# A change to a kernel

A Trainium2 kernel in Tile. Each change is traced through the code before it is run; then its result is given, and at the end why.

## The inputs

The reference program's inputs, by name, type and shape:

~~~text
x: float32 [16, 1024, 256]
adj: int32 [1024, 1024]
L0_gnn_mlp1_w: float32 [256, 512]
L0_gnn_mlp1_b: float32 [512]
L0_gnn_mlp2_w: float32 [512, 256]
L0_gnn_mlp2_b: float32 [256]
L0_gnn_W_fc: float32 [512, 512]
L0_gnn_a_fc: float32 [1024, 1]
L0_gnn_W_hand: float32 [256, 256]
L0_gnn_a_hand: float32 [512, 1]
L1_gnn_W: float32 [256, 256]
L1_gnn_a: float32 [512, 1]
~~~

## The kernel

This version passes the check below. Parts that the changes do not touch are left out, as marked.

~~~python
from contextlib import ExitStack
import concourse.bass as bass
import concourse.tile as tile
from concourse import mybir
from concourse._compat import with_exitstack
from concourse.masks import make_identity
F32 = mybir.dt.float32
BF16 = mybir.dt.bfloat16
I32 = mybir.dt.int32
U8 = mybir.dt.uint8
AF = mybir.ActivationFunctionType
OP = mybir.AluOpType
AX = mybir.AxisListType
PSUM = bass.MemoryType.PSUM
P = 128
HALF = 512
BIG = 1.0e30
# ... lines 18 to 25 stand in the diff
    H = w1.shape[1]
    NT = N // P
    FC = F // P
    HC = H // P
    NH = N // HALF
    TH = HALF // P
    const = ctx.enter_context(tc.tile_pool(name="const", bufs=1))
    big = ctx.enter_context(tc.tile_pool(name="big", bufs=1))
    work = ctx.enter_context(tc.tile_pool(name="work", bufs=2))
    small = ctx.enter_context(tc.tile_pool(name="small", bufs=3))
    psum = ctx.enter_context(tc.tile_pool(name="psum", bufs=1, space=PSUM))
    def mm_psum(name):
        return psum.tile([P, HALF], F32, tag="mm", name=name, bufs=4)
    def tr_psum(name):
        return psum.tile([P, HALF], F32, tag="tr", name=name, bufs=2)
    def bc_psum(name):
        return psum.tile([P, NH, HALF], F32, tag="bc", name=name, bufs=1)
    def load_x(b):
        xt = big.tile([P, NT, F], F32, tag="x", name=f"x_{b}", bufs=2)
        nc.sync.dma_start(xt, x[b].rearrange("(t p) f -> p t f", p=P))
        return xt
    x_next = load_x(0)
    ident = const.tile([P, P], F32, name="ident")
    make_identity(nc, ident)
    ident16 = const.tile([P, P], BF16, name="ident16")
    nc.vector.tensor_copy(ident16, ident)
    ones = const.tile([P, 1], F32, name="ones")
    nc.vector.memset(ones, 1.0)
    power = const.tile([P, NT], F32, name="power")
    nc.vector.memset(power, -0.5)
    neg1 = const.tile([P, 1], F32, name="neg1")
    nc.vector.memset(neg1, -1.0)
    w1_sb = const.tile([P, FC, H], F32, name="w1_sb")
    nc.sync.dma_start(w1_sb, w1.rearrange("(c p) h -> p c h", p=P))
    b1_sb = const.tile([P, HC], F32, name="b1_sb")
    nc.sync.dma_start(b1_sb, b1.rearrange("(c p) -> p c", p=P))
    b2_sb = const.tile([P, FC], F32, name="b2_sb")
    nc.sync.dma_start(b2_sb, b2.rearrange("(c p) -> p c", p=P))
    def broadcast_rows(src, n):
        return bass.AP(tensor=src.tensor, offset=src.offset, ap=[[0, P], [1, n]])
    def attention_weight(src, vec, kc, fo, parts, first, name):
        per = fo // parts
        t = const.tile([P, kc, parts, per + first], F32, name=name)
        for g in range(parts):
            nc.sync.dma_start(
                t[:, :, g, first:],
                src[:, g * per:(g + 1) * per].rearrange("(c p) f -> p c f", p=P))
        a_bc = big.tile([P, 2, fo], F32, tag="hnat", name=name + "_a", bufs=1)
        nc.sync.dma_start(a_bc.rearrange("p s f -> p (s f)"), broadcast_rows(vec, 2 * fo))
        for s in range(2):
            col = t[:, :, s, 0] if parts == 2 else t[:, :, 0, s]
            for c in range(kc):
                acc = small.tile([P, 2], F32, tag="wacc", name="wacc")
                for g in range(parts):
                    junk = work.tile([P, HALF], F32, tag="w", name="wjunk")
                    nc.vector.scalar_tensor_tensor(
                        junk[:, :per], t[:, c, g, first:], 1.0,
                        a_bc[:, s, g * per:(g + 1) * per], op0=OP.mult, op1=OP.mult,
                        accum_out=acc[:, g:g + 1])
                if parts == 2:
                    nc.vector.tensor_add(col[:, c:c + 1], acc[:, 0:1], acc[:, 1:2])
                else:
                    nc.vector.tensor_copy(col[:, c:c + 1], acc[:, 0:1])
        return t
    wfc_sb = attention_weight(w_fc, a_fc, HC, H, 2, 1, "wfc_sb")
    w2_sb = const.tile([P, HC, F], F32, name="w2_sb")
    nc.sync.dma_start(w2_sb, w2.rearrange("(c p) o -> p c o", p=P))
    wh_sb = attention_weight(w_hand, a_hand, FC, F, 1, 2, "wh_sb")
    wl_sb = attention_weight(w_l1, a_l1, FC, F, 1, 2, "wl_sb")
    valid = [const.tile([P, NT, N], U8, name=f"valid{k}") for k in range(2)]
    masked = [const.tile([P, NT, N], U8, name=f"masked{k}") for k in range(2)]
    empty = [const.tile([P, NT], F32, name=f"empty{k}") for k in range(2)]
    def build_masks(t):
        for h in range(NH):
            a_t = work.tile([P, HALF], I32, tag="w", name="adj_t")
            nc.sync.dma_start(a_t, adj[t * P:(t + 1) * P, h * HALF:(h + 1) * HALF])
            for k, cmp in enumerate((OP.is_gt, OP.not_equal)):
                nc.vector.tensor_scalar(valid[k][:, t, h * HALF:(h + 1) * HALF], a_t, 0.0, None,
                                        op0=cmp)
        for k in range(2):
            some = small.tile([P, 1], F32, tag="some", name="some")
            nc.vector.tensor_reduce(some, valid[k][:, t, :], AX.X, OP.max)
            nc.vector.tensor_scalar(empty[k][:, t:t + 1], some, 1.0, BIG, op0=OP.subtract,
                                    op1=OP.mult)
            miss = work.tile([P, N], BF16, tag="e1", name="miss")
            nc.vector.tensor_scalar(miss, valid[k][:, t, :], 0.0, some, op0=OP.is_equal,
                                    op1=OP.mult)
            pt = psum.tile([P, NT, P], BF16, tag="tr", name="mask_ps", bufs=2)
            for j in range(NT):
                nc.tensor.transpose(pt[:, j, :], miss[:, j * P:(j + 1) * P], ident16)
            nc.vector.tensor_copy(masked[k][:, :, t * P:(t + 1) * P], pt)
    def norm_transpose(xt, b, which):
        stats = small.tile([P, NT, nc.vector.BN_STATS_DIM], F32, tag="stats", name="stats")
        mv = small.tile([P, NT, nc.vector.BN_AGGR_DIM], F32, tag="mv", name="mv")
# ... lines 120 to 122 left out
        rstd = small.tile([P, NT], F32, tag="rstd", name="rstd")
        nc.gpsimd.tensor_scalar_add(rstd, mv[:, :, 1], EPS)
        nc.gpsimd.tensor_tensor(rstd, rstd, power, OP.pow)
        hT = big.tile([P, FC, N], F32, tag="hT", name=f"hT{which}_{b}", bufs=2)
# ... lines 127 to 130 left out
                hn = work.tile([P, F], F32, tag="hn", name=f"hn{which}_{b}_{t}")
# ... lines 132 to 138 left out
    def row_broadcast(dst, col):
        for u in range(len(col)):
            nc.tensor.transpose(dst[:, u * P:(u + 1) * P], col[u].to_broadcast([P, P]), ident)
    def cols(t2d, first=0, n=None):
        n = t2d.shape[1] if n is None else n
        return [t2d[:, first + u:first + u + 1] for u in range(n)]
    def dense_attention(h_nat, b, resT):
        f1, f2 = h_nat[:, :, 0, 0], h_nat[:, :, 1, 0]
        r2 = bc_psum(f"r2d_{b}")
        row_broadcast(r2.rearrange("p a n -> p (a n)"),
                      [h_nat[:, t, 1, 0:1] for t in range(NT)])
        top = small.tile([P, 3], F32, tag="top", name=f"top_{b}")
# ... lines 151 to 153 left out
        bd = small.tile([P, 2, NT], F32, tag="bd", name=f"bd_{b}")
# ... lines 155 to 159 left out
        nc.vector.scalar_tensor_tensor(m, s, SLOPE_A, s, op0=OP.mult, op1=OP.max)
# ... lines 161 to 168 left out
            rows = work.tile([P, 2, HALF], F32, tag="rows", name=f"rowsd_{b}_{h}")
            nc.scalar.copy(rows, rows_ps)
            att = []
            part = work.tile([P, HALF], F32, tag="part", name=f"part_{b}_{h}", bufs=1)
# ... lines 173 to 175 left out
                a_t = big.tile([P, HALF], F32, tag="att", name=f"attd_{b}_{h}_{j}", bufs=16)
# ... lines 177 to 195 left out
            rec = small.tile([P, TH], F32, tag="rec", name=f"rec_{b}_{h}")
# ... lines 197 to 205 left out
                hp = work.tile([P, HALF], F32, tag="e1", name=f"hp_{b}_{h}_{c}")
                nc.vector.tensor_mul(hp, accs[c], inv)
                e = work.tile([P, HALF], F32, tag="e2", name=f"e_{b}_{h}_{c}")
# ... lines 209 to 213 left out
    def project(hT, w_sb, kc, name):
        t_out = big.tile([P, NT, 2 + F + 1], F32, tag="hm", name=name, bufs=1)
        nc.gpsimd.memset(t_out[:, :, 2 + F:], 1.0)
        for t in range(NT):
            ps = mm_psum(f"{name}_{t}")
            for c in range(kc):
                nc.tensor.matmul(ps[:, :2 + F], lhsT=hT[:, c, t * P:(t + 1) * P],
                                 rhs=w_sb[:, c, 0, :], start=(c == 0), stop=(c == kc - 1))
            nc.scalar.copy(t_out[:, t, :2 + F], ps[:, :2 + F])
        return t_out
    def masked_attention(hm, k, slope, name, finish):
        f1, f2 = hm[:, :, 0], hm[:, :, 1]
        r2 = bc_psum(f"r2_{name}")
# ... lines 227 to 232 left out
        nc.scalar.activation(g, r2f, AF.Identity, bias=lift[:, 1:2])
        mx = small.tile([P, NT], F32, tag="mx", name=f"mx_{name}")
        for t in range(NT):
            junk = work.tile([P, N], BF16, tag="junk", name=f"junk_{name}_{t}", bufs=1)
# ... lines 237 to 242 left out
        nc.vector.scalar_tensor_tensor(m, s, slope, s, op0=OP.mult, op1=OP.max)
# ... lines 244 to 252 left out
            rows = work.tile([P, 2, HALF], F32, tag="rows", name=f"rows_{name}_{h}")
# ... lines 254 to 258 left out
                a_t = big.tile([P, HALF], F32, tag="att", name=f"att_{name}_{h}_{j}", bufs=16)
# ... lines 260 to 271 left out
    def mlp1(hT, b):
        resT = big.tile([P, HC, N], F32, tag="resT", name=f"resT_{b}", bufs=1)
        for h in range(NH):
            for c in range(HC):
                ps = mm_psum(f"m1_{b}_{h}_{c}")
                for kc in range(FC):
                    nc.tensor.matmul(ps, lhsT=w1_sb[:, kc, c * P:(c + 1) * P],
                                     rhs=hT[:, kc, h * HALF:(h + 1) * HALF],
                                     start=(kc == 0), stop=(kc == FC - 1))
                nc.scalar.activation(resT[:, c, h * HALF:(h + 1) * HALF], ps, AF.Relu,
                                     bias=b1_sb[:, c:c + 1])
        return resT
    def fc_tile(b):
        return big.tile([P, NT, 2, F + 1], F32, tag="hnat", name=f"hnat_{b}", bufs=1)
    def project_fc(resT, h_nat, b, tiles):
        for t in tiles:
            for g in range(2):
                ps = mm_psum(f"h_{b}_{t}_{g}")
                for kc in range(HC):
                    nc.tensor.matmul(ps[:, :F + 1], lhsT=resT[:, kc, t * P:(t + 1) * P],
                                     rhs=wfc_sb[:, kc, g, :], start=(kc == 0), stop=(kc == HC - 1))
                nc.scalar.copy(h_nat[:, t, g, :], ps[:, :F + 1])
    def mlp2(resT, b):
        oT = big.tile([P, FC, N], F32, tag="hT", name=f"oT_{b}", bufs=2)
        for h in range(NH):
            for c in range(FC):
                ps = mm_psum(f"m2_{b}_{h}_{c}")
                for kc in range(HC):
                    nc.tensor.matmul(ps, lhsT=w2_sb[:, kc, c * P:(c + 1) * P],
                                     rhs=resT[:, kc, h * HALF:(h + 1) * HALF],
                                     start=(kc == 0), stop=(kc == HC - 1))
                nc.scalar.activation(oT[:, c, h * HALF:(h + 1) * HALF], ps, AF.Relu,
                                     bias=b2_sb[:, c:c + 1])
        hm = project(oT, wh_sb, FC, f"hm0_{b}")
        o_nat = big.tile([P, NT, F], F32, tag="onat", name=f"onat_{b}", bufs=1)
        for q in range(NT // 2):
            ps = tr_psum(f"on_{b}_{q}")
            for u in range(2):
                for c in range(FC):
                    t = 2 * q + u
                    nc.tensor.transpose(ps[:, u * F + c * P:u * F + (c + 1) * P],
                                        oT[:, c, t * P:(t + 1) * P], ident)
            nc.scalar.activation(o_nat[:, 2 * q:2 * q + 2, :],
                                 ps.rearrange("p (u f) -> p u f", u=2), AF.Identity, bias=neg1)
        return hm, o_nat
    def finish_gnn0(xt, o_nat, b):
        def finish(t, ps):
            rec = small.tile([P, 1], F32, tag="rec1", name=f"rec0_{b}_{t}")
            nc.vector.reciprocal(rec, ps[:, F:F + 1])
            e = work.tile([P, F], F32, tag="e2", name=f"e0_{b}_{t}")
            nc.vector.tensor_scalar(e, ps[:, :F], rec, 0.0, op0=OP.mult, op1=OP.min)
            pos = work.tile([P, F], F32, tag="e1", name=f"pos_{b}_{t}")
            nc.scalar.activation(pos, ps[:, :F], AF.Relu, scale=rec)
            nc.scalar.activation(e, e, AF.Exp)
            nc.scalar.activation(e, e, AF.Exp, bias=neg1)
            nc.gpsimd.tensor_add(pos, pos, o_nat[:, t, :])
            nc.gpsimd.tensor_add(e, e, pos)
            nc.vector.scalar_tensor_tensor(xt[:, t, :], e, 0.0, xt[:, t, :], op0=OP.max, op1=OP.add)
        return finish
    def finish_gnn1(xt, b):
        def finish(t, ps):
            rec = small.tile([P, 1], F32, tag="rec1", name=f"rec1_{b}_{t}")
            nc.vector.reciprocal(rec, ps[:, F:F + 1])
            r = work.tile([P, F], F32, tag="e1", name=f"r_{b}_{t}")
            nc.scalar.activation(r, ps[:, :F], AF.Relu, scale=rec)
            nc.gpsimd.tensor_add(xt[:, t, :], xt[:, t, :], r)
            if t % TH == TH - 1:
                t0 = t - TH + 1
                nc.sync.dma_start(out[b, t0 * P:(t + 1) * P, :].rearrange("(t p) f -> p t f", p=P),
                                  xt[:, t0:t + 1, :])
        return finish
    resT = mlp1(norm_transpose(x_next, 0, 0), 0)
    h_nat = fc_tile(0)
    project_fc(resT, h_nat, 0, range(NT))
    for b in range(NB):
        xt, more = x_next, b + 1 < NB
        if more:
            x_next = load_x(b + 1)
        dense_attention(h_nat, b, resT)
        if b == 0:
            for t in range(NT):
                build_masks(t)
        hm, o_nat = mlp2(resT, b)
        if more:
            resT = mlp1(norm_transpose(x_next, b + 1, 0), b + 1)
        masked_attention(hm, 0, SLOPE_A, f"a_{b}", finish_gnn0(xt, o_nat, b))
        if more:
            h_nat = fc_tile(b + 1)
            project_fc(resT, h_nat, b + 1, range(NT // 2))
        hm = project(norm_transpose(xt, b, 1), wl_sb, FC, f"hm1_{b}")
# ... lines 362 to 367 stand in the diff
    import numpy as _np
    import concourse.bacc as _bacc
    from concourse.bass_utils import run_bass_kernel_spmd as _run
    nc = _bacc.Bacc("TRN2", target_bir_lowering=False, num_devices=1)
    arrays, args = {}, []
    for name in _INS:
        a = _np.ascontiguousarray(inputs[name])
        arrays[f"in_{name}_dram"] = a
        args.append(nc.dram_tensor(f"in_{name}_dram", a.shape, mybir.dt.from_np(a.dtype),
                                   kind="ExternalInput").ap())
    args.append(nc.dram_tensor("out_0_dram", inputs['x'].shape, F32, kind="ExternalOutput").ap())
    with tile.TileContext(nc) as tc:
        two_layer_gat(tc, *args)
    r = _run(nc, [arrays], core_ids=[0])
    return r.results[0]["out_0_dram"]
~~~

## The check

Each version is built for the chip and then run in the instruction-level simulator with its race detector on. The run must end, and the outputs must be finite and agree with the reference within bounds. A version can fail by a data race, a semaphore race, a deadlock, NaN or inf, wrong values, a read of memory that it has not written, or a refusal by the build. The simulator fills memory that was never written with NaN and refuses most reads of bytes that still belong to an earlier tile. Tile gives a tile its slot at its first write; tiles of one tag take their slots in the order in which the code first writes them, while other ready work may be reordered; a deadlock over slots is found when the kernel is built.

## Change 1, to the kernel above

~~~diff
--- before.py
+++ after.py
@@ -18,8 +18,595 @@
 EPS = 1e-5
 SLOPE_A = 0.2
 SLOPE_B = 0.01
+from functools import partial
+SPREAD = 60.0
+W_MIN = 1.0e-27
+D_MIN = 1.0e-7
 @with_exitstack
-def two_layer_gat(ctx: ExitStack, tc: tile.TileContext, x, adj, w1, b1, w2, b2, w_fc, a_fc,
+def fast_path(ctx: ExitStack, tc: tile.TileContext, alarm, x, adj, w1, b1, w2, b2, w_fc, a_fc,
+              w_hand, a_hand, w_l1, a_l1, out):
+    nc = tc.nc
+    NB, N, F = x.shape
+    H = w1.shape[1]
+    NT = N // P
+    FC = F // P
+    HC = H // P
+    NH = N // HALF
+    TH = HALF // P
+    R = H + 2
+    K = H + 1
+    const = ctx.enter_context(tc.tile_pool(name="const", bufs=1))
+    big = ctx.enter_context(tc.tile_pool(name="big", bufs=1))
+    work = ctx.enter_context(tc.tile_pool(name="work", bufs=2))
+    small = ctx.enter_context(tc.tile_pool(name="small", bufs=3))
+    psum = ctx.enter_context(tc.tile_pool(name="psum", bufs=1, space=PSUM))
+    dram = ctx.enter_context(tc.tile_pool(name="dram", bufs=1, space=bass.MemoryType.DRAM))
+    def mm_psum(name):
+        return psum.tile([P, HALF], F32, tag="mm", name=name, bufs=4)
+    def tr_psum(name):
+        return psum.tile([P, HALF], F32, tag="tr", name=name, bufs=2)
+    def bc_psum(name):
+        return psum.tile([P, NH * HALF], F32, tag="bc", name=name, bufs=1)
+    def load_x(b, name):
+        xt = big.tile([P, NT, F], F32, tag="x", name=f"{name}_{b}", bufs=2)
+        nc.sync.dma_start(xt, x[b].rearrange("(t p) f -> p t f", p=P))
+        return xt
+    x_first = load_x(0, "xn")
+    ident = const.tile([P, P], F32, name="ident")
+    make_identity(nc, ident)
+    ident16 = const.tile([P, P], BF16, name="ident16")
+    nc.vector.tensor_copy(ident16, ident)
+    power = const.tile([P, NT], F32, name="power")
+    nc.vector.memset(power, -0.5)
+    neg1 = const.tile([P, 1], F32, name="neg1")
+    nc.vector.memset(neg1, -1.0)
+    upto = const.tile([P, P], F32, name="upto")
+    nc.gpsimd.memset(upto, 1.0)
+    nc.gpsimd.affine_select(out=upto, in_=upto, pattern=[[1, P]], compare_op=OP.is_ge, fill=0.0,
+                            base=0, channel_multiplier=-1)
+    after = const.tile([P, P], F32, name="after")
+    nc.vector.tensor_scalar(after, upto, -1.0, 1.0, op0=OP.mult, op1=OP.add)
+    w1_sb = const.tile([P, FC, H], F32, name="w1_sb")
+    nc.sync.dma_start(w1_sb, w1.rearrange("(c p) h -> p c h", p=P))
+    b1_sb = const.tile([P, HC], F32, name="b1_sb")
+    nc.sync.dma_start(b1_sb, b1.rearrange("(c p) -> p c", p=P))
+    b2_sb = const.tile([P, FC], F32, name="b2_sb")
+    nc.sync.dma_start(b2_sb, b2.rearrange("(c p) -> p c", p=P))
+    def broadcast_rows(src, n):
+        return bass.AP(tensor=src.tensor, offset=src.offset, ap=[[0, P], [1, n]])
+    def attention_weight(src, vec, kc, fo, parts, name):
+        per = fo // parts
+        extra = 2 // parts
+        lo = 0 if parts == 2 else extra
+        t = const.tile([P, kc, parts, per + extra], F32, name=name)
+        for g in range(parts):
+            nc.sync.dma_start(
+                t[:, :, g, lo:lo + per],
+                src[:, g * per:(g + 1) * per].rearrange("(c p) f -> p c f", p=P))
+        a_bc = big.tile([P, 2, fo], F32, tag="seq", name=name + "_a", bufs=2)
+        nc.sync.dma_start(a_bc.rearrange("p s f -> p (s f)"), broadcast_rows(vec, 2 * fo))
+        for s in range(2):
+            col = t[:, :, s, per] if parts == 2 else t[:, :, 0, s]
+            for c in range(kc):
+                acc = small.tile([P, 2], F32, tag="wacc", name="wacc")
+                for g in range(parts):
+                    junk = work.tile([P, HALF], F32, tag="e1", name="wjunk")
+                    nc.vector.scalar_tensor_tensor(
+                        junk[:, :per], t[:, c, g, lo:lo + per], 1.0,
+                        a_bc[:, s, g * per:(g + 1) * per], op0=OP.mult, op1=OP.mult,
+                        accum_out=acc[:, g:g + 1])
+                if parts == 2:
+                    nc.vector.tensor_add(col[:, c:c + 1], acc[:, 0:1], acc[:, 1:2])
+                else:
+                    nc.vector.tensor_copy(col[:, c:c + 1], acc[:, 0:1])
+        return t
+    wfc_sb = attention_weight(w_fc, a_fc, HC, H, 2, "wfc_sb")
+    w2_sb = const.tile([P, HC, F], F32, name="w2_sb")
+    nc.sync.dma_start(w2_sb, w2.rearrange("(c p) o -> p c o", p=P))
+    wh_sb = attention_weight(w_hand, a_hand, FC, F, 1, "wh_sb")
+    wl_sb = attention_weight(w_l1, a_l1, FC, F, 1, "wl_sb")
+    sorted_d = [dram.tile([N, R], F32, name=f"sorted{k}") for k in range(2)]
+    fine_d = [dram.tile([N + 1, 2 * K], F32, name=f"fine{k}") for k in range(2)]
+    coarse_d = [dram.tile([P + 1, 2 * K], F32, name=f"coarse{k}") for k in range(2)]
+    zero = work.tile([1, K], F32, tag="carry", name="zero", bufs=2)
+    nc.vector.memset(zero, 0.0)
+    for k in range(2):
+        for s in range(2):
+            nc.sync.dma_start(fine_d[k][N:N + 1, s * K:(s + 1) * K], zero)
+            nc.sync.dma_start(coarse_d[k][s * P:s * P + 1, s * K:(s + 1) * K], zero)
+    edge = const.tile([P, NT, N], U8, name="edge")
+    trouble = const.tile([P, 2], F32, name="trouble")
+    nc.vector.memset(trouble, 0.0)
+    def build_masks(t):
+        valid = work.tile([P, N], BF16, tag="e1", name="valid")
+        low = small.tile([P, NH + 1], F32, tag="low", name="low")
+        for h in range(NH):
+            a_t = work.tile([P, HALF], I32, tag="e2", name="adj_t")
+            nc.sync.dma_start(a_t, adj[t * P:(t + 1) * P, h * HALF:(h + 1) * HALF])
+            nc.vector.tensor_scalar(valid[:, h * HALF:(h + 1) * HALF], a_t, 0.0, None, op0=OP.is_gt)
+            nc.vector.tensor_reduce(low[:, h:h + 1], a_t, AX.X, OP.min)
+        nc.vector.tensor_reduce(low[:, NH:], valid, AX.X, OP.max)
+        nc.vector.tensor_scalar(low[:, NH:], low[:, NH:], 0.5, None, op0=OP.subtract)
+        none = small.tile([P, 1], F32, tag="none", name="none")
+        nc.vector.tensor_scalar(none, low[:, NH:], 0.0, None, op0=OP.is_lt)
+        nc.vector.tensor_scalar(valid, valid, none, None, op0=OP.max)
+        bad = small.tile([P, NH + 1], F32, tag="bad", name="bad")
+        nc.vector.tensor_scalar(bad, low, 0.0, None, op0=OP.is_lt)
+        for h in range(NH + 1):
+            nc.vector.tensor_max(trouble[:, 0:1], trouble[:, 0:1], bad[:, h:h + 1])
+        pt = psum.tile([P, NT, P], BF16, tag="tr", name="mask_ps", bufs=2)
+        for j in range(NT):
+            nc.tensor.transpose(pt[:, j, :], valid[:, j * P:(j + 1) * P], ident16)
+        nc.vector.tensor_copy(edge[:, :, t * P:(t + 1) * P], pt)
+    table = []
+    def at(lo, hi, steps):
+        for i, step in enumerate(steps):
+            table.append((lo + (hi - lo) * i / len(steps), len(table), step))
+    def cols(t2d, first=0, n=None):
+        n = t2d.shape[1] if n is None else n
+        return [t2d[:, first + u:first + u + 1] for u in range(n)]
+    def row_broadcast(dst, col):
+        for u in range(len(col)):
+            nc.tensor.transpose(dst[:, u * P:(u + 1) * P], col[u].to_broadcast([P, P]), ident)
+    class Norm:
+        def __init__(self, get_x, b, which):
+            self.get_x, self.name = get_x, f"{which}_{b}"
+            self.mv = self.hT = None
+        def stats(self, t):
+            if self.mv is None:
+                self.mv = small.tile([P, NT, nc.vector.BN_AGGR_DIM], F32, tag="mv",
+                                     name=f"mv{self.name}")
+                self.rstd = small.tile([P, NT], F32, tag="rstd", name=f"rstd{self.name}")
+            st = small.tile([P, nc.vector.BN_STATS_DIM], F32, tag="stats", name="stats")
+            nc.vector.bn_stats(st, self.get_x()[:, t, :])
+            nc.vector.bn_aggr(self.mv[:, t, :], st)
+        def root(self, h):
+            r = self.rstd[:, h * TH:(h + 1) * TH]
+            nc.gpsimd.tensor_scalar_add(r, self.mv[:, h * TH:(h + 1) * TH, 1], EPS)
+            nc.gpsimd.tensor_tensor(r, r, power[:, :TH], OP.pow)
+        def turn(self, t):
+            h, u = divmod(t, TH)
+            if self.hT is None:
+                self.hT = big.tile([P, FC, N], F32, tag="hT", name=f"hT{self.name}", bufs=2)
+            if u == 0:
+                self.ps = [tr_psum(f"nt{self.name}_{h}_{c}") for c in range(FC)]
+            hn = work.tile([P, F], F32, tag="hn", name=f"hn{self.name}_{t}")
+            nc.vector.tensor_scalar(hn, self.get_x()[:, t, :], self.mv[:, t, 0:1],
+                                    self.rstd[:, t:t + 1], op0=OP.subtract, op1=OP.mult)
+            for c in range(FC):
+                nc.tensor.transpose(self.ps[c][:, u * P:(u + 1) * P], hn[:, c * P:(c + 1) * P],
+                                    ident)
+            if u == TH - 1:
+                for c in range(FC):
+                    nc.scalar.activation(self.hT[:, c, h * HALF:(h + 1) * HALF], self.ps[c],
+                                         AF.Relu)
+        def stats_steps(self, h):
+            return [partial(self.stats, t) for t in half(h)] + [partial(self.root, h)]
+        def turn_steps(self, h):
+            return [partial(self.turn, t) for t in half(h)]
+    def half(h):
+        return range(h * TH, (h + 1) * TH)
+    class Masked:
+        def __init__(self, get_hT, w_sb, slope, b, which):
+            self.get_hT, self.w_sb, self.slope, self.name = get_hT, w_sb, slope, f"{which}_{b}"
+            self.hm = None
+            self.att = {}
+            self.out = {}
+        def project(self, t):
+            if self.hm is None:
+                self.hm = big.tile([P, NT, 2 + F + 1], F32, tag="hm", name=f"hm{self.name}",
+                                   bufs=1)
+                nc.gpsimd.memset(self.hm[:, :, 2 + F:], 1.0)
+            ps = mm_psum(f"p{self.name}_{t}")
+            hT = self.get_hT()
+            for c in range(FC):
+                nc.tensor.matmul(ps[:, :2 + F], lhsT=hT[:, c, t * P:(t + 1) * P],
+                                 rhs=self.w_sb[:, c, 0, :], start=(c == 0), stop=(c == FC - 1))
+            nc.scalar.copy(self.hm[:, t, :2 + F], ps[:, :2 + F])
+        def extremes(self):
+            f2 = self.hm[:, :, 1]
+            self.ext = small.tile([P, 2], F32, tag="ext", name=f"ext{self.name}")
+            nc.vector.tensor_reduce(self.ext[:, 0:1], f2, AX.X, OP.max)
+            nc.vector.tensor_reduce(self.ext[:, 1:2], f2, AX.X, OP.min)
+        def vectors(self):
+            slope = self.slope
+            f1, f2 = self.hm[:, :, 0], self.hm[:, :, 1]
+            ext_ps = tr_psum(f"extps{self.name}")
+            row_broadcast(ext_ps[:, :2 * P], cols(self.ext))
+            top = small.tile([P, 4], F32, tag="top", name=f"top{self.name}")
+            nc.vector.tensor_reduce(top[:, 0:1], ext_ps[:, :P], AX.X, OP.max)
+            nc.vector.tensor_reduce(top[:, 1:2], ext_ps[:, P:2 * P], AX.X, OP.min)
+            g = small.tile([P, NT], F32, tag="g", name=f"g{self.name}")
+            nc.vector.tensor_scalar(g, f1, top[:, 0:1], 0.0, op0=OP.add, op1=OP.max)
+            nc.vector.tensor_scalar(top[:, 2:3], top[:, 0:1], slope - 1.0, None, op0=OP.mult)
+            nc.vector.tensor_scalar(top[:, 3:4], top[:, 0:1], -slope, None, op0=OP.mult)
+            nc.vector.scalar_tensor_tensor(trouble[:, 1:2], top[:, 0:1], top[:, 1:2],
+                                           trouble[:, 1:2], op0=OP.subtract, op1=OP.max)
+            self.qwd = qwd = small.tile([P, 3, NT], F32, tag="qwd", name=f"qwd{self.name}")
+            nc.scalar.activation(qwd[:, 0, :], g, AF.Exp, scale=slope - 1.0)
+            nc.scalar.activation(qwd[:, 1, :], f2, AF.Exp, bias=top[:, 2:3], scale=1.0 - slope)
+            nc.scalar.activation(qwd[:, 2, :], f2, AF.Exp, bias=top[:, 3:4], scale=slope)
+            nc.vector.tensor_scalar_max(qwd[:, 1, :], qwd[:, 1, :], W_MIN)
+            nc.vector.tensor_scalar_max(qwd[:, 2, :], qwd[:, 2, :], D_MIN)
+        def row(self):
+            rows_ps = bc_psum(f"rowsps{self.name}")
+            row_broadcast(rows_ps, cols(self.qwd[:, 0, :]))
+            self.rows = work.tile([P, N], F32, tag="rows", name=f"rows{self.name}")
+            nc.scalar.copy(self.rows, rows_ps)
+        def scale(self, j):
+            nc.scalar.activation(self.hm[:, j, 2:], self.hm[:, j, 2:], AF.Copy,
+                                 scale=self.qwd[:, 2, j:j + 1])
+        def weight(self, h, j):
+            a_t = big.tile([P, HALF], F32, tag="att", name=f"att{self.name}_{h}_{j}", bufs=12)
+            nc.vector.scalar_tensor_tensor(a_t, self.rows[:, h * HALF:(h + 1) * HALF],
+                                           self.qwd[:, 1, j:j + 1],
+                                           edge[:, j, h * HALF:(h + 1) * HALF], op0=OP.max,
+                                           op1=OP.mult)
+            self.att[h, j] = a_t
+        def product(self, t):
+            h, u = divmod(t, TH)
+            ps = self.out[t] = mm_psum(f"o{self.name}_{t}")
+            for j in range(NT):
+                nc.tensor.matmul(ps[:, :F + 1], lhsT=self.att[h, j][:, u * P:(u + 1) * P],
+                                 rhs=self.hm[:, j, 2:], start=(j == 0), stop=(j == NT - 1))
+    class Gnn0(Masked):
+        def finish(self, t, o_nat):
+            ps, name = self.out[t], f"{self.name}_{t}"
+            rec = small.tile([P, 1], F32, tag="rec1", name=f"rec{name}")
+            nc.vector.reciprocal(rec, ps[:, F:F + 1])
+            e = self.e = work.tile([P, F], F32, tag="e2", name=f"e{name}")
+            nc.vector.tensor_scalar(e, ps[:, :F], rec, 0.0, op0=OP.mult, op1=OP.min)
+            pos = work.tile([P, F], F32, tag="e1", name=f"pos{name}")
+            nc.scalar.activation(pos, ps[:, :F], AF.Relu, scale=rec)
+            nc.scalar.activation(e, e, AF.Exp)
+            nc.scalar.activation(e, e, AF.Exp, bias=neg1)
+            nc.gpsimd.tensor_add(pos, pos, o_nat[:, t, :])
+            nc.gpsimd.tensor_add(e, e, pos)
+            self.out[t] = e
+        def update(self, t, xt):
+            nc.vector.scalar_tensor_tensor(xt[:, t, :], self.out[t], 0.0, xt[:, t, :], op0=OP.max,
+                                           op1=OP.add)
+    class Gnn1(Masked):
+        def finish(self, t, xt, b):
+            ps = self.out[t]
+            rec = small.tile([P, 1], F32, tag="rec1", name=f"rec{self.name}_{t}")
+            nc.vector.reciprocal(rec, ps[:, F:F + 1])
+            r = work.tile([P, F], F32, tag="e1", name=f"r{self.name}_{t}")
+            nc.scalar.activation(r, ps[:, :F], AF.Relu, scale=rec)
+            nc.gpsimd.tensor_add(xt[:, t, :], xt[:, t, :], r)
+        def store(self, h, xt, b):
+            nc.sync.dma_start(out[b, h * HALF:(h + 1) * HALF, :].rearrange("(t p) f -> p t f", p=P),
+                              xt[:, h * TH:(h + 1) * TH, :])
+    class Dense:
+        def __init__(self, b):
+            self.b = b
+            self.resT = self.h_nat = self.oT = self.o_nat = None
+            self.hps = {}
+            self.got = {}
+        def mlp1(self, h, c, hT):
+            if self.resT is None:
+                self.resT = big.tile([P, HC, N], F32, tag="resT", name=f"resT_{self.b}", bufs=2)
+            ps = mm_psum(f"m1_{self.b}_{h}_{c}")
+            for kc in range(FC):
+                nc.tensor.matmul(ps, lhsT=w1_sb[:, kc, c * P:(c + 1) * P],
+                                 rhs=hT[:, kc, h * HALF:(h + 1) * HALF],
+                                 start=(kc == 0), stop=(kc == FC - 1))
+            nc.scalar.activation(self.resT[:, c, h * HALF:(h + 1) * HALF], ps, AF.Relu,
+                                 bias=b1_sb[:, c:c + 1])
+        def project(self, t, g):
+            if self.h_nat is None:
+                self.h_nat = big.tile([P, NT, 2, F + 1], F32, tag="seq", name=f"hnat_{self.b}",
+                                      bufs=2)
+                self.fs = small.tile([P, 2, NT], F32, tag="fs", name=f"fs_{self.b}")
+            ps = mm_psum(f"h_{self.b}_{t}_{g}")
+            for kc in range(HC):
+                nc.tensor.matmul(ps[:, :F + 1], lhsT=self.resT[:, kc, t * P:(t + 1) * P],
+                                 rhs=wfc_sb[:, kc, g, :], start=(kc == 0), stop=(kc == HC - 1))
+            nc.scalar.copy(self.h_nat[:, t, g, :], ps[:, :F + 1])
+            if g == 0:
+                nc.gpsimd.tensor_copy(self.fs[:, 0, t:t + 1], self.h_nat[:, t, 0, F:])
+                nc.gpsimd.memset(self.h_nat[:, t, 0, F:], 1.0)
+        def row(self):
+            b = self.b
+            nc.vector.tensor_copy(self.fs[:, 1, :], self.h_nat[:, :, 1, F])
+            ext = small.tile([P, 1], F32, tag="ext", name=f"extd_{b}")
+            nc.vector.tensor_reduce(ext, self.fs[:, 1, :], AX.X, OP.max)
+            r2_ps = bc_psum(f"r2ps_{b}")
+            row_broadcast(r2_ps, cols(self.fs[:, 1, :]))
+            self.r2 = work.tile([P, N], F32, tag="rows", name=f"r2_{b}")
+            nc.scalar.copy(self.r2, r2_ps)
+            ext_ps = tr_psum(f"extdps_{b}")
+            row_broadcast(ext_ps[:, :P], [ext])
+            self.top = small.tile([P, 3], F32, tag="topd", name=f"topd_{b}")
+            nc.vector.tensor_reduce(self.top[:, 0:1], ext_ps[:, :P], AX.X, OP.max)
+            nc.vector.tensor_scalar(self.top[:, 1:2], self.top[:, 0:1], -1.0, None, op0=OP.mult)
+            nc.vector.tensor_scalar(self.top[:, 2:3], self.top[:, 0:1], -SLOPE_A, None,
+                                    op0=OP.mult)
+            self.ranks = small.tile([P, 3, NT], F32, tag="rank", name=f"rank_{b}")
+            nc.gpsimd.memset(self.ranks[:, 0, :], 0.0)
+            self.place = small.tile([P, NT], I32, tag="place", name=f"place_{b}")
+        def rank(self, t):
+            r2, rank = self.r2, self.ranks
+            s = self.fs[:, 1, t:t + 1]
+            junk = work.tile([P, N], U8, tag="junk", name=f"junk_{self.b}_{t}", bufs=1)
+            if t:
+                nc.vector.tensor_scalar(junk[:, :t * P], r2[:, :t * P], s, None, op0=OP.is_le,
+                                        op1=OP.add, accum_out=rank[:, 0, t:t + 1])
+            nc.vector.tensor_scalar(junk[:, t * P:], r2[:, t * P:], s, None, op0=OP.is_lt,
+                                    op1=OP.add, accum_out=rank[:, 1, t:t + 1])
+            nc.vector.scalar_tensor_tensor(junk[:, t * P:(t + 1) * P], r2[:, t * P:(t + 1) * P], s,
+                                           after, op0=OP.is_equal, op1=OP.mult,
+                                           accum_out=rank[:, 2, t:t + 1])
+            nc.vector.scalar_tensor_tensor(self.place[:, t:t + 1], rank[:, 0, t:t + 1],
+                                           rank[:, 1, t:t + 1], rank[:, 2, t:t + 1], op0=OP.add,
+                                           op1=OP.add)
+        def scatter(self, t):
+            made = nc.gpsimd.indirect_dma_start(
+                out=sorted_d[self.b % 2][:, :],
+                out_offset=bass.IndirectOffsetOnAxis(ap=self.place[:, t:t + 1], axis=0),
+                in_=self.h_nat[:, t].rearrange("p g f -> p (g f)"), in_offset=None)
+            tc.declare_no_dep(made.ins, group=f"scatter{self.b}", reason="distinct rows")
+        def query(self):
+            f1 = self.fs[:, 0, :]
+            self.q = small.tile([P, NT], F32, tag="qd", name=f"qd_{self.b}")
+            nc.vector.tensor_scalar(self.q, f1, self.top[:, 0:1], 0.0, op0=OP.add, op1=OP.max)
+            nc.scalar.activation(self.q, self.q, AF.Exp, scale=SLOPE_A - 1.0)
+            self.signs = small.tile([P, NT], F32, tag="signs", name=f"signs_{self.b}")
+        def sign(self, t):
+            junk = work.tile([P, N], mybir.dt.int8, tag="junk2", name=f"junk2_{self.b}_{t}",
+                             bufs=1)
+            nc.scalar.activation(junk, self.r2, AF.Sign, bias=self.fs[:, 0, t:t + 1],
+                                 accum_out=self.signs[:, t:t + 1])
+        def count(self):
+            self.k = k = small.tile([P, 2, NT], I32, tag="k", name=f"k_{self.b}")
+            nc.vector.tensor_scalar(k[:, 0, :], self.signs, -0.5, N / 2, op0=OP.mult, op1=OP.add)
+            nc.vector.tensor_scalar(k[:, 1, :], k[:, 0, :], 3, None, op0=OP.arith_shift_right)
+        def read_sorted(self):
+            self.xs = big.tile([P, NT, R], F32, tag="seq", name=f"xs_{self.b}", bufs=2)
+            nc.sync.dma_start(self.xs, sorted_d[self.b % 2].rearrange("(p r) f -> p r f", p=P))
+        def sums_begin(self):
+            b, xs = self.b, self.xs
+            self.bd = small.tile([P, 2, NT], F32, tag="bd", name=f"bd_{b}")
+            nc.scalar.activation(self.bd[:, 0, :], xs[:, :, K], AF.Exp, bias=self.top[:, 1:2],
+                                 scale=1.0)
+            nc.scalar.activation(self.bd[:, 1, :], xs[:, :, K], AF.Exp, bias=self.top[:, 2:3],
+                                 scale=SLOPE_A)
+            self.tt = big.tile([P, NT, K], F32, tag="seq", name=f"tt_{b}", bufs=2)
+            self.all_t = work.tile([P, K], F32, tag="all", name=f"all_{b}", bufs=1)
+            nc.gpsimd.memset(self.tt[:, 0, :], 0.0)
+        def sum_before(self, r):
+            xs, bd, tt = self.xs, self.bd, self.tt
+            if r == 0:
+                nc.vector.tensor_scalar(tt[:, 1, :], xs[:, 0, :K], bd[:, 1, 0:1], None, op0=OP.mult)
+            else:
+                nc.vector.scalar_tensor_tensor(tt[:, r + 1, :] if r + 1 < NT else self.all_t,
+                                               xs[:, r, :K], bd[:, 1, r:r + 1], tt[:, r, :],
+                                               op0=OP.mult, op1=OP.add)
+        def write_before(self):
+            nc.sync.dma_start(fine_d[self.b % 2][:N, :K].rearrange("(p r) f -> p r f", p=P),
+                              self.tt)
+        def sum_behind(self, r):
+            xs, bd = self.xs, self.bd
+            if r == NT - 1:
+                nc.vector.tensor_scalar(xs[:, r, :K], xs[:, r, :K], bd[:, 0, r:r + 1], None,
+                                        op0=OP.mult)
+            else:
+                nc.vector.scalar_tensor_tensor(xs[:, r, :K], xs[:, r, :K], bd[:, 0, r:r + 1],
+                                               xs[:, r + 1, :K], op0=OP.mult, op1=OP.add)
+        def write_behind(self):
+            nc.sync.dma_start(fine_d[self.b % 2][:N, K:].rearrange("(p r) f -> p r f", p=P),
+                              self.xs[:, :, :K])
+        def carry(self, s):
+            lhsT, total = ((upto, self.all_t), (after, self.xs[:, 0, :]))[s]
+            carry = work.tile([P, K], F32, tag="carry", name=f"carry_{self.b}_{s}", bufs=2)
+            for lo, n in ((0, F + 1), (F + 1, F)):
+                ps = mm_psum(f"carry_{self.b}_{s}_{lo}")
+                nc.tensor.matmul(ps[:, :n], lhsT=lhsT, rhs=total[:, lo:lo + n], start=True,
+                                 stop=True)
+                nc.scalar.copy(carry[:, lo:lo + n], ps[:, :n])
+            coarse = coarse_d[self.b % 2]
+            nc.sync.dma_start(coarse[:P, K:] if s else coarse[1:P + 1, :K], carry)
+        def gather(self, h, coarse, u):
+            if h not in self.got:
+                self.got[h] = big.tile([P, TH, 2 * K], F32, tag="seq", name=f"got_{self.b}_{h}",
+                                       bufs=2)
+            t = h * TH + u
+            nc.gpsimd.indirect_dma_start(
+                out=self.got[h][:, u, :], out_offset=None,
+                in_=(coarse_d if coarse else fine_d)[self.b % 2][:, :],
+                in_offset=bass.IndirectOffsetOnAxis(ap=self.k[:, coarse, t:t + 1], axis=0),
+                **({"compute_op": OP.add} if coarse else {}))
+        def share(self, h):
+            got = self.got[h]
+            qh = self.q[:, h * TH:(h + 1) * TH]
+            self.den = den = small.tile([P, 2, TH], F32, tag="den", name=f"den_{self.b}_{h}")
+            nc.vector.tensor_mul(den[:, 0, :], got[:, :, F], qh)
+            nc.vector.tensor_add(den[:, 0, :], den[:, 0, :], got[:, :, K + F])
+            nc.vector.reciprocal(den[:, 0, :], den[:, 0, :])
+            nc.vector.tensor_mul(den[:, 1, :], den[:, 0, :], qh)
+        def mean(self, h, u):
+            got, den, name = self.got[h], self.den, f"{self.b}_{h}_{u}"
+            part = work.tile([P, K], F32, tag="part", name=f"part_{name}")
+            nc.scalar.activation(part, got[:, u, :K], AF.Copy, scale=den[:, 1, u:u + 1])
+            hp = self.hps[u] = work.tile([P, K], F32, tag="hp", name=f"hp_{name}", bufs=TH)
+            nc.vector.scalar_tensor_tensor(hp, got[:, u, K:], den[:, 0, u:u + 1], part,
+                                           op0=OP.mult, op1=OP.add)
+        def merge(self, h, c):
+            ps = self.ps = tr_psum(f"hpT_{self.b}_{h}_{c}")
+            lo = c * P + (c >= HC // 2)
+            for u in range(TH):
+                nc.tensor.transpose(ps[:, u * P:(u + 1) * P], self.hps[u][:, lo:lo + P], ident)
+            dst = self.resT[:, c, h * HALF:(h + 1) * HALF]
+            e = self.e = work.tile([P, HALF], F32, tag="e2", name=f"e_{self.b}_{h}_{c}")
+            nc.vector.tensor_scalar_min(e, ps, 0.0)
+            nc.scalar.activation(e, e, AF.Exp)
+            nc.scalar.activation(e, e, AF.Exp, bias=neg1)
+            nc.vector.scalar_tensor_tensor(dst, ps, 0.0, dst, op0=OP.max, op1=OP.add)
+        def merge_end(self, h, c, e):
+            dst = self.resT[:, c, h * HALF:(h + 1) * HALF]
+            nc.vector.scalar_tensor_tensor(dst, e, -1.0, dst, op0=OP.add, op1=OP.add)
+        def merge_steps(self, h):
+            def step(c):
+                if c:
+                    last = self.e
+                if c < HC:
+                    self.merge(h, c)
+                if c:
+                    self.merge_end(h, c - 1, last)
+            return [partial(step, c) for c in range(HC + 1)]
+        def mlp2(self, h, c):
+            if self.oT is None:
+                self.oT = big.tile([P, FC, N], F32, tag="hT", name=f"oT_{self.b}", bufs=2)
+            ps = mm_psum(f"m2_{self.b}_{h}_{c}")
+            for kc in range(HC):
+                nc.tensor.matmul(ps, lhsT=w2_sb[:, kc, c * P:(c + 1) * P],
+                                 rhs=self.resT[:, kc, h * HALF:(h + 1) * HALF],
+                                 start=(kc == 0), stop=(kc == HC - 1))
+            nc.scalar.activation(self.oT[:, c, h * HALF:(h + 1) * HALF], ps, AF.Relu,
+                                 bias=b2_sb[:, c:c + 1])
+        def natural(self, q):
+            if self.o_nat is None:
+                self.o_nat = big.tile([P, NT, F], F32, tag="onat", name=f"onat_{self.b}", bufs=1)
+            ps = tr_psum(f"on_{self.b}_{q}")
+            for u in range(2):
+                for c in range(FC):
+                    t = 2 * q + u
+                    nc.tensor.transpose(ps[:, u * F + c * P:u * F + (c + 1) * P],
+                                        self.oT[:, c, t * P:(t + 1) * P], ident)
+            nc.scalar.activation(self.o_nat[:, 2 * q:2 * q + 2, :],
+                                 ps.rearrange("p (u f) -> p u f", u=2), AF.Identity, bias=neg1)
+    PERIOD = 142.0
+    xn = {0: x_first}
+    xs = {}
+    norm1, norm2, dense, gnn0, gnn1 = {}, {}, {}, {}, {}
+    def load_first(b):
+        xn[b] = load_x(b, "xn")
+    def load_again(b):
+        xs[b] = load_x(b, "x")
+    for b in range(NB):
+        dense[b] = Dense(b)
+        norm1[b] = Norm(lambda b=b: xn[b], b, 0)
+        norm2[b] = Norm(lambda b=b: xs[b], b, 1)
+        gnn0[b] = Gnn0(lambda b=b: dense[b].oT, wh_sb, SLOPE_A, b, "a")
+        gnn1[b] = Gnn1(lambda b=b: norm2[b].hT, wl_sb, SLOPE_B, b, "b")
+    def each(f, *ranges):
+        out = [()]
+        for r in ranges:
+            out = [o + (i,) for o in out for i in r]
+        return [partial(f, *o) for o in out]
+    def first_norm(t0, b):
+        n = norm1[b]
+        at(t0 - 22, t0 - 18, n.stats_steps(0))
+        at(t0 - 18, t0 - 14, n.stats_steps(1))
+        at(t0 - 2, t0 + 1, n.turn_steps(0))
+        at(t0 + 1, t0 + 4, n.turn_steps(1))
+    def first_mlp(spans, b):
+        d = dense[b]
+        steps = [lambda h=h, c=c: d.mlp1(h, c, norm1[b].hT) for h in range(NH) for c in range(HC)]
+        for lo, hi, first, last in spans:
+            at(lo, hi, steps[first:last])
+    def dense_begin(t0, b):
+        d = dense[b]
+        at(t0 + 4, t0 + 18, [partial(d.project, t, 1) for t in range(NT)])
+        at(t0 + 18, t0 + 34, [partial(d.project, t, 0) for t in range(NT)])
+        at(t0 + 21, t0 + 22, [d.row])
+        at(t0 + 22.5, t0 + 37.5, each(d.rank, range(NT)))
+        at(t0 + 24.4, t0 + 39.4, each(d.scatter, range(NT)))
+        at(t0 + 40, t0 + 40, [d.query])
+        at(t0 + 41, t0 + 41, [d.read_sorted])
+    def dense_sums(t0, b):
+        d = dense[b]
+        at(t0 + 51, t0 + 51, [d.sums_begin])
+        at(t0 + 52, t0 + 60, each(d.sum_before, range(NT)))
+        at(t0 + 60, t0 + 60, [d.write_before])
+        at(t0 + 60, t0 + 69, each(d.sum_behind, range(NT - 1, -1, -1)))
+        at(t0 + 69, t0 + 69, [d.write_behind])
+        at(t0 + 64, t0 + 81, each(d.sign, range(NT)))
+        at(t0 + 71.5, t0 + 72.5, each(d.carry, range(2)))
+        at(t0 + 81, t0 + 81, [d.count])
+    def dense_end(t0, b):
+        d = dense[b]
+        for h in range(NH):
+            at(t0 + 88 + 11 * h, t0 + 92 + 11 * h, each(d.gather, [h], [0], range(TH)))
+            at(t0 + 92 + 11 * h, t0 + 99 + 11 * h, each(d.gather, [h], [1], range(TH)))
+            at(t0 + 104 + 9 * h, t0 + 104 + 9 * h, [partial(d.share, h)])
+            at(t0 + 104 + 9 * h, t0 + 107 + 9 * h, each(d.mean, [h], range(TH)))
+            at(t0 + 107 + 9 * h, t0 + 116 + 9 * h, d.merge_steps(h))
+            at(t0 + 118 + 10.5 * h, t0 + 125 + 10.5 * h, each(d.mlp2, [h], range(FC)))
+            at(t0 + 125 + 10.5 * h, t0 + 128.5 + 10.5 * h, each(gnn0[b].project, half(h)))
+        at(t0 + 139.2, t0 + 139.2, [gnn0[b].extremes])
+        at(t0 + 139.3, t0 + 139.9, each(d.natural, range(NT // 2)))
+    def weigh_first(t0, b):
+        m = gnn0[b]
+        at(t0 + 0.9, t0 + 0.9, [m.vectors])
+        at(t0 + 5, t0 + 5, [m.row])
+        at(t0 + 6, t0 + 12, each(m.scale, range(NT)))
+        at(t0 + 6, t0 + 13, each(m.weight, [0], range(NT)))
+        at(t0 + 13, t0 + 17, each(m.weight, [1], range(TH)))
+    def masked_first(t0, b):
+        m = gnn0[b]
+        at(t0 + 8, t0 + 8, [partial(load_again, b)])
+        at(t0 + 34, t0 + 62, each(m.product, range(NT)))
+        at(t0 + 47.6, t0 + 48, each(m.weight, [1], range(TH, NT)))
+        at(t0 + 37.5, t0 + 65.5, [lambda t=t: m.finish(t, dense[b].o_nat) for t in range(NT)])
+        at(t0 + 42.5, t0 + 70.5, [lambda t=t: m.update(t, xs[b]) for t in range(NT)])
+        n = norm2[b]
+        for h in range(NH):
+            at(t0 + 43.5 + 14 * h, t0 + 57.5 + 14 * h, each(n.stats, half(h)))
+            at(t0 + 55 + 14 * h, t0 + 55 + 14 * h, [partial(n.root, h)])
+        at(t0 + 57, t0 + 60, n.turn_steps(0))
+        at(t0 + 70.5, t0 + 73, n.turn_steps(1))
+    def masked_second(t0, b):
+        m = gnn1[b]
+        at(t0 + 62, t0 + 66, each(m.project, half(0)))
+        at(t0 + 73, t0 + 77, each(m.project, half(1)))
+        at(t0 + 77.2, t0 + 77.2, [m.extremes])
+        at(t0 + 80, t0 + 80, [m.vectors])
+        at(t0 + 84, t0 + 84, [m.row])
+        at(t0 + 84.1, t0 + 87.4, each(m.scale, range(NT)))
+        at(t0 + 84.2, t0 + 87.5, each(m.weight, [0], range(NT)))
+        at(t0 + 88.5, t0 + 92, each(m.weight, [1], range(TH)))
+        at(t0 + 88, t0 + 116, each(m.product, range(NT)))
+        at(t0 + 101.6, t0 + 102, each(m.weight, [1], range(TH, NT)))
+        at(t0 + 91.5, t0 + 119.5, [lambda t=t: m.finish(t, xs[b], b) for t in range(NT)])
+        for h in range(NH):
+            at(t0 + 105 + 14 * h, t0 + 105 + 14 * h, [lambda h=h: m.store(h, xs[b], b)])
+    base = -1 * PERIOD
+    first_norm(base, 0)
+    first_mlp([(base + 4, base + 4, 0, 2 * HC)], 0)
+    dense_begin(base + 5, 0)
+    at(base + 5, base + 5, [partial(load_first, 1)])
+    first_norm(base + 60, 1)
+    first_mlp([(base + 66, base + 80, 0, 2 * HC)], 1)
+    at(base + 51.5, base + 87.5, each(build_masks, range(NT)))
+    dense_sums(base + 5, 0)
+    dense_end(base, 0)
+    at(base + 70, base + 70, [partial(load_first, 2)])
+    for b in range(NB):
+        base = b * PERIOD
+        weigh_first(base, b)
+        masked_first(base, b)
+        masked_second(base, b)
+        if b + 1 < NB:
+            dense_begin(base, b + 1)
+            dense_sums(base, b + 1)
+            dense_end(base, b + 1)
+        if b + 2 < NB:
+            first_norm(base, b + 2)
+            first_mlp([(base + 66, base + 71, 0, 3), (base + 77, base + 87, 3, 2 * HC)], b + 2)
+        if b + 3 < NB:
+            at(base + 20, base + 20, [partial(load_first, b + 3)])
+    with tc.manual_schedule():
+        for _, _, step in sorted(table, key=lambda entry: entry[:2]):
+            step()
+    nc.vector.tensor_scalar(trouble[:, 1:2], trouble[:, 1:2], SPREAD, None, op0=OP.is_gt)
+    nc.vector.tensor_max(trouble[:, 0:1], trouble[:, 0:1], trouble[:, 1:2])
+    all_ps = tr_psum("all_ps")
+    row_broadcast(all_ps[:, :P], [trouble[:, 0:1]])
+    nc.vector.tensor_reduce(trouble[:, 1:2], all_ps[:, :P], AX.X, OP.max)
+    nc.vector.tensor_copy(alarm, trouble[0:1, 1:2])
+@with_exitstack
+def general_path(ctx: ExitStack, tc: tile.TileContext, x, adj, w1, b1, w2, b2, w_fc, a_fc,
                   w_hand, a_hand, w_l1, a_l1, out):
     nc = tc.nc
     NB, N, F = x.shape
@@ -362,6 +949,14 @@
         if more:
             project_fc(resT, h_nat, b + 1, range(NT // 2, NT))
         masked_attention(hm, 1, SLOPE_B, f"b_{b}", finish_gnn1(xt, b))
+def two_layer_gat(tc, *args):
+    nc = tc.nc
+    with tc.tile_pool(name="alarm", bufs=1) as pool:
+        alarm = pool.tile([1, 1], I32, name="alarm")
+        fast_path(tc, alarm, *args)
+        with tc.If(nc.values_load(alarm[0:1, 0:1], min_val=0, max_val=1,
+                                  skip_runtime_bounds_check_because="it is 0 or 1") > 0):
+            general_path(tc, *args)
 _INS = ['x', 'adj', 'L0_gnn_mlp1_w', 'L0_gnn_mlp1_b', 'L0_gnn_mlp2_w', 'L0_gnn_mlp2_b',
         'L0_gnn_W_fc', 'L0_gnn_a_fc', 'L0_gnn_W_hand', 'L0_gnn_a_hand', 'L1_gnn_W', 'L1_gnn_a']
 def kernel(**inputs):
~~~

### Trace

1. Hunk 1 adds constants, a `partial` import and `fast_path`, and renames the old function `general_path`. `fast_path` has its own pools, with `seq` (2 slots), `att` (12), `hT`, `x` and `resT` (2), PSUM `mm` 4, `tr` 2, `bc` 1, and DRAM tiles `sorted`, `fine`, `coarse`. The steps run from a timed table under `tc.manual_schedule()`. Hunk 2 adds `two_layer_gat`, which loads `alarm` into a register and runs `general_path` inside `tc.If`.

2. Does it fit? The shapes suggest N=1024, F=256, H=512, so NT=8, FC=2, HC=4, K=513, R=514. Bytes per partition, padded to 32:
 - const: 512+256+32+32+512+512+4096+32+32+8224+4096+2080+2080+8192+32 = 30720.
 - big: x 16384, hT 16384, seq 2·16448 = 32896, resT 32768, hm 8288, att 24576, onat 8192, giving 139488.
 - work: carry 4160, e1 4096, e2 4096, hn 2048, rows 8192, junk 1024, junk2 1024, all 2080, part 4160, hp 8320, giving 39200.
 - small: fifteen tags of 32, four of 64, two of 96, times 3, giving 2784. The alarm adds 32.
 The total is 212224. The Trainium skill's SBUF page leaves about 208 KiB (212992) after the descriptor scratch. It fits by about 600 bytes. PSUM takes 4+2+2 = 8 banks, exactly all.

3. Do `seq` slots deadlock in table order? First writes for b=1 come at hnat 4, xs 41, tt 51, got_0 88 and got_1 99. tt needs hnat's slot, whose last scatter is at 24.4+13.1 = 37.5. got_0 takes tt's slot, last read by `write_before` at 60. got_1 takes xs's, whose last reader is `carry(1)` at 72. The next hnat needs got_0, last read by `mean` before 107. All releases precede.

4. The `tr` tag is tighter: `Norm.turn` holds both slots from u=0 to u=3. Turns for norm1 fall at -2, -1.25, -0.5, 0.25, then 1 to 3.25. `vectors` takes a `tr` tile at 0.9, between 0.25 and 1. `natural` ends at -2.25, before -2. In the prologue the turns sit at 58 to 60.25 and 61 to 63.25; `build_masks` lies at 56, 60.5 and 65, again in the gap. Norm2 turns at 57 to 59.25 and 70.5 to 72.4 meet no other `tr` user. No cycle.

5. `mm`: product t+1 is entered at 37.5+3.5t together with finish t, and the product is earlier in the table, so two are held while other users take and release one. Four slots suffice.

6. `att`: eight tiles for h=0 and four for h=1 fill 12. The other four at 47.6 to 47.9 reuse slots freed by product 3 at 44.5, before product 4 at 48. For gnn1, product 3 is at 98.5, weights at 101.6, product 4 at 102. These close.

7. `e2`: finish t at 37.5+3.5t, update t at 42.5+3.5t. Finish 2 (44.5) follows update 0 (42.5), so two are live. In `merge_steps`, `last = self.e` is taken before `merge` replaces it. `hp`: the last reader of h=0 is c=3 at 112.4; `mean(1,0)` is at 113.

8. `hT`: norm1_2 is written at 0.25 into the slot of norm1_1, whose mlp1 ended by -62. norm2_0 at 59 takes oT_0, last read by `natural`. oT_1 at 118 takes norm2_0, last read by gnn1's `project` before 77. `x`: xs_0 at 8 takes xn_1; xn_3 at 20 takes xn_2, last read at 3.25. `rows`: gnn1's at 84 takes gnn0's, last used at 47.9. `resT_2` at 66 takes resT_0, finished by -6.

9. Are the scatter rows really distinct, as `declare_no_dep` claims? Earlier tiles count `is_le`, the own and later tiles count `is_lt`, and `after` (1 where p>i) adds earlier equals within the tile. That is a stable rank, a permutation of 0..1023. `rank[:, 0, 0]`, skipped for t=0, is covered by `nc.gpsimd.memset(self.ranks[:, 0, :], 0.0)`. The DMA page warns about repeated indices; none repeat. The group is one batch's scatters, so the printed call leaves the ordering against `read_sorted` to Tile.

10. Are all gathered DRAM bytes written? k lies in 0..1024. `fine` rows 0..1023 come from the two writes, row 1024 from `zero`. For k>>3 in 0..128, `coarse[1:P+1, :K]` plus zero row 0, and `coarse[:P, K:]` plus zero row 128, cover everything. `tt[:, 0, :]` is memset and `sum_before` writes 1..7 and `all_t`.

11. Values. `upto[p,i]`=1 for p<=i, so row i+1 holds the chunks before it; `after` gives the chunks behind. `fine` holds exclusive prefixes and inclusive suffixes in a chunk. Negative count is N/2 - signs/2; a tie rounds to either side, and both branches agree at zero. q = exp(-0.8·max(f1+max,0)) scales the negative side; the maximum element contributes 1 on whichever side applies, so the denominator is positive. Column F carries 1; `lo = c*P + (c >= HC // 2)` skips it. Column K=513 is f2. Masked weights max(q,w)·d reproduce leaky-ReLU softmax.

12. The accumulating gather follows the plain gather into the same `got` slice; the skill requires the earlier DMA's completion. Tile tracks that tile, and nothing exempts these gathers. `store(0)` at 105 follows finish 3 at 102.

13. Operand legality: every SBUF-PSUM vector instruction has one PSUM tensor; GpSimd touches only SBUF; indirect, accumulating DMAs are on GpSimd. The shift works on I32 in and out. `accum_out` columns are F32, though `junk` is U8 or int8.

14. The fallback: an empty row, a negative adj or a spread above 60 raises `alarm`; then `general_path` rewrites `out`. `trouble` is memset first. The fast pools close with their ExitStack before the If, so space does not add.

15. Weighing: no fault found. The riskiest access is the unordered scatter, closed by the stable-rank construction; the narrow space margin and builder rules for `If` and `declare_no_dep` remain as doubts. The forecast is a pass.

Verdict before the run: it passes the check (chance of passing: 73 in 100).

### Result

The version passed the check. It also gave the right result on a Trainium2 chip.

## Why change 1 passed

A near version deadlocked:

~~~text
DeadlockException: Deadlock detected!
Tile mask_ps_675 (needed by I-676, InstMatmult from kernel.py::139) is waiting for a slot of tag 'tr' of pool 'psum' (bufs=2); all of that tag's slots are held by nt0_1_1_0_649, nt0_1_1_1_650.
If the tiles on a line above must be live at the same time, raise bufs= for their tag or give some of them another tag.
  line 974, in kernel: with tile.TileContext(nc) as tc:
~~~

From that version to this one:

~~~diff
--- before.py
+++ after.py
@@ -530,14 +530,14 @@
             at(t0 + 88 + 11 * h, t0 + 92 + 11 * h, each(d.gather, [h], [0], range(TH)))
             at(t0 + 92 + 11 * h, t0 + 99 + 11 * h, each(d.gather, [h], [1], range(TH)))
-            at(t0 + 105 + 8 * h, t0 + 105 + 8 * h, [partial(d.share, h)])
-            at(t0 + 105 + 8 * h, t0 + 108 + 8 * h, each(d.mean, [h], range(TH)))
-            at(t0 + 108 + 8 * h, t0 + 118 + 8 * h, d.merge_steps(h))
+            at(t0 + 104 + 9 * h, t0 + 104 + 9 * h, [partial(d.share, h)])
+            at(t0 + 104 + 9 * h, t0 + 107 + 9 * h, each(d.mean, [h], range(TH)))
+            at(t0 + 107 + 9 * h, t0 + 116 + 9 * h, d.merge_steps(h))
             at(t0 + 118 + 10.5 * h, t0 + 125 + 10.5 * h, each(d.mlp2, [h], range(FC)))
             at(t0 + 125 + 10.5 * h, t0 + 128.5 + 10.5 * h, each(gnn0[b].project, half(h)))
         at(t0 + 139.2, t0 + 139.2, [gnn0[b].extremes])
-        at(t0 + 139.5, t0 + 142, each(d.natural, range(NT // 2)))
+        at(t0 + 139.3, t0 + 139.9, each(d.natural, range(NT // 2)))
     def weigh_first(t0, b):
         m = gnn0[b]
-        at(t0 + 0, t0 + 0, [m.vectors])
+        at(t0 + 0.9, t0 + 0.9, [m.vectors])
         at(t0 + 5, t0 + 5, [m.row])
         at(t0 + 6, t0 + 12, each(m.scale, range(NT)))
@@ -564,5 +564,5 @@
         at(t0 + 80, t0 + 80, [m.vectors])
         at(t0 + 84, t0 + 84, [m.row])
-        at(t0 + 84, t0 + 90, each(m.scale, range(NT)))
+        at(t0 + 84.1, t0 + 87.4, each(m.scale, range(NT)))
         at(t0 + 84.2, t0 + 87.5, each(m.weight, [0], range(NT)))
         at(t0 + 88.5, t0 + 92, each(m.weight, [1], range(TH)))
@@ -579,5 +579,5 @@
     first_norm(base + 60, 1)
     first_mlp([(base + 66, base + 80, 0, 2 * HC)], 1)
-    at(base + 52, base + 88, each(build_masks, range(NT)))
+    at(base + 51.5, base + 87.5, each(build_masks, range(NT)))
     dense_sums(base + 5, 0)
     dense_end(base, 0)
~~~

The place where it could most easily have broken is the two-slot PSUM tag `tr`. `Norm.turn` takes both slots when `u == 0` (one per `c`, FC = 2 by the message's two names) and frees them only after the activations at `u == TH - 1`. Any other `tr` tile first written between those steps waits for a slot whose release comes later in the manual order.

For `first_norm(base + 60, 1)` the second half's four turns stand at 61, 61.75, 62.5 and 63.25. In the near version `each(build_masks, range(NT))` ran from 52 to 88 in steps of 4.5, so its third call also fell at 61. The sort key's second element is the table index, and `first_norm` was entered earlier, so turn 0 went first. The mask transpose then needed a slot before turn 3. The message names exactly that: `mask_ps_675` waits while `nt0_1_1_0_649` and `nt0_1_1_1_650` (norm 0, batch 1, half 1, both `c`) hold the tag.

The line `at(base + 51.5, base + 87.5, each(build_masks, range(NT)))` puts the calls at 56, 60.5 and 65. The first half's turns end at 60.25, so 60.5 lies in the gap before 61, and 65 comes after 63.25. The deciding rule comes from the message and the code's table.

The trace in hindsight. The forecast was right. Step 4 decided it: it places the masks at 56, 60.5 and 65, outside the turns at 58 to 60.25 and at 61 to 63.25. 

Step 2 rests on inferred shapes ("The shapes suggest"), with a margin of about 600 bytes. Steps 9 and 12 leave ordering to Tile. The pass settles that the build accepts the space, the `If` and `declare_no_dep`; the scatter named riskiest raised no race in the simulator, and the chip run gave the right result. Step 11 leaves the floors `W_MIN` and `D_MIN` unmentioned: at spread 60 the smallest values are about 1.6e-26 and 6e-6, above both, and a larger spread raises the alarm.

To carry over. When steps are merged by hand-written times under a manual schedule, list for each tag the intervals in which a group holds all its slots, and check that no other first write of that tag falls inside one, settling equal times by the sort's tie rule.
